# A change to a kernel

A Trainium2 kernel in Tile for eight cores. Each change is traced through the code before it is run; then its result is given, and at the end why.

## The inputs

From the reference program:

~~~python
kernel_name = 'mk_decoder_postln_d1_seqx_r4_303fdc'
~~~

The reference program's inputs, by name, type and shape, before any split over the cores:

~~~text
x: bfloat16 [32, 256, 256]
ctx_1024: bfloat16 [32, 256, 256]
L0_attn_Wq: bfloat16 [256, 256]
L0_attn_Wf: bfloat16 [256, 256]
L0_attn_Wi: bfloat16 [256, 256]
L0_attn_g_weight: bfloat16 [256]
L0_attn_Wo: bfloat16 [256, 256]
L0_xattn_w_kv: bfloat16 [256, 2048]
L0_xattn_w_q: bfloat16 [256, 1024]
L0_xattn_w_out1: bfloat16 [1024, 256]
L0_xattn_w_out2: bfloat16 [256, 256]
L0_xattn_gamma: bfloat16 [256]
L0_ffn_gate_w: bfloat16 [256, 8]
L0_ffn_gate_b: bfloat16 [8]
L0_ffn_w1: bfloat16 [8, 256, 512]
L0_ffn_b1: bfloat16 [8, 512]
L0_ffn_w2: bfloat16 [8, 512, 256]
L0_ffn_b2: bfloat16 [8, 256]
~~~

## The kernel

This version passes the check below.

~~~python
import contextlib
import numpy as np
from concourse import mybir
BF = mybir.dt.bfloat16
F32 = mybir.dt.float32
U16 = mybir.dt.uint16
I32 = mybir.dt.int32
A = mybir.ActivationFunctionType
OP = mybir.AluOpType
X = mybir.AxisListType.X
C_Q = 0.5 * 32 ** -0.5
LN_EPS = 1e-5
def input_shard_spec():
    s = (("core_a", "core_b", "hbm"), None, None)
    return {"x": s, "ctx_1024": s}
def level_masks():
    s = np.arange(32)[:, None]
    t = np.arange(32)[None, :]
    def lev(h):
        return (s // (2 * h) == t // (2 * h)) & ((s // h) % 2 == 0) & ((t // h) % 2 == 1)
    ms = [lev(1), lev(2), lev(4), lev(8) | lev(16)]
    return np.tile(np.stack(ms, axis=1).astype(np.uint16), (4, 1, 1))
def kernel(tc, ins, outs):
    nc = tc.nc
    V, S, G, T = nc.vector, nc.scalar, nc.gpsimd, nc.tensor
    out = outs[0]
    with contextlib.ExitStack() as es:
        cst = es.enter_context(tc.sbuf_pool(name="cst", bufs=1))
        wk = es.enter_context(tc.sbuf_pool(name="wk", bufs=2))
        sm = es.enter_context(tc.sbuf_pool(name="sm", bufs=4))
        ps = es.enter_context(tc.psum_pool(name="ps", bufs=1))
        body = es.enter_context(contextlib.ExitStack())
        body.enter_context(tc.block(schedule_with_timeline_sim=True))
        glst = contextlib.ExitStack()
        gl = glst.enter_context(tc.sbuf_pool(name="gl", bufs=1))
        NB = {"g": 4, "s": 2, "o": 2}
        def bank(tag, shape, dt=F32):
            return ps.tile(shape, dt, name="p" + tag, tag="p" + tag, bufs=NB[tag])
        def merge(*streams):
            live = [[t, i, t, n, g] for i, (t, n, g) in enumerate(streams)]
            while live:
                u = min(live, key=lambda u: (u[0], u[1]))
                try:
                    u[0] = u[2] + u[3] * next(u[4])
                except StopIteration:
                    live.remove(u)
        xt = cst.tile([128, 8, 256], BF, name="xt", tag="xt")
        ctx = cst.tile([128, 2050], BF, name="ctx")
        ct = ctx[:, 0:2048].rearrange("p (t d) -> p t d", d=256)
        wq1 = cst.tile([128, 2, 256], BF, name="wq1")
        wf1 = cst.tile([128, 2, 256], BF, name="wf1")
        wi1 = cst.tile([128, 2, 256], BF, name="wi1")
        wo1 = cst.tile([128, 2, 256], BF, name="wo1")
        wkv = gl.tile([128, 2, 2048], BF, name="wkv")
        wq2 = cst.tile([128, 2, 1024], BF, name="wq2")
        wu1 = cst.tile([128, 8, 256], BF, name="wu1")
        wu2 = cst.tile([128, 2, 256], BF, name="wu2")
        gw = cst.tile([128, 2], BF, name="gw")
        gam = cst.tile([128, 256], BF, name="gam")
        gtw = cst.tile([128, 2, 8], BF, name="gtw")
        gtb = cst.tile([128, 8], BF, name="gtb")
        b1r = cst.tile([32, 128], BF, name="b1r")
        b2r = cst.tile([8, 256], BF, name="b2r")
        mask = cst.tile([128, 4, 32], U16, name="mask")
        w1 = cst.tile([128, 8, 2, 512], BF, name="w1")
        w2 = cst.tile([128, 8, 4, 256], BF, name="w2")
        mt = nc.inline_tensor(level_masks().reshape(128, 128), name="lmask")
        def wload(eng, t, n):
            eng.dma_start(out=t[:], in_=ins[n].rearrange("(k p) n -> p k n", p=128))
        xs = ins["x"].rearrange("b (i p) d -> p (b i) d", p=128)
        cs = ins["ctx_1024"].rearrange("b (i p) d -> p (b i) d", p=128)
        nc.sync.dma_start(out=xt[:, 0:2], in_=xs[:, 0:2])
        wload(nc.scalar, wf1, "L0_attn_Wf")
        wload(nc.scalar, wq1, "L0_attn_Wq")
        wload(nc.sync, wi1, "L0_attn_Wi")
        nc.sync.dma_start(out=mask[:].rearrange("p a b -> p (a b)"), in_=mt[:])
        nc.sync.dma_start(out=xt[:, 2:4], in_=xs[:, 2:4])
        nc.sync.dma_start(out=ct[:, 0:4], in_=cs[:, 0:4])
        wload(nc.sync, wkv, "L0_xattn_w_kv")
        nc.sync.dma_start(out=xt[:, 4:8], in_=xs[:, 4:8])
        nc.sync.dma_start(out=ct[:, 4:8], in_=cs[:, 4:8])
        wload(nc.sync, wo1, "L0_attn_Wo")
        nc.sync.dma_start(out=gw[:], in_=ins["L0_attn_g_weight"].rearrange("(k p) -> p k", p=128))
        wload(nc.sync, wq2, "L0_xattn_w_q")
        wload(nc.sync, wu1, "L0_xattn_w_out1")
        wload(nc.sync, wu2, "L0_xattn_w_out2")
        nc.sync.dma_start(out=gam[:], in_=ins["L0_xattn_gamma"][:].partition_broadcast(128))
        wload(nc.sync, gtw, "L0_ffn_gate_w")
        nc.sync.dma_start(out=gtb[:], in_=ins["L0_ffn_gate_b"][:].partition_broadcast(128))
        nc.sync.dma_start(out=b1r[:], in_=ins["L0_ffn_b1"].rearrange("e (m p) -> (e m) p", p=128))
        nc.sync.dma_start(out=b2r[:], in_=ins["L0_ffn_b2"][:, :])
        for e in range(8):
            nc.sync.dma_start(out=w1[:, e], in_=ins["L0_ffn_w1"][e].rearrange("(k p) n -> p k n", p=128))
            nc.sync.dma_start(out=w2[:, e], in_=ins["L0_ffn_w2"][e].rearrange("(k p) n -> p k n", p=128))
        ident = cst.tile([128, 128], BF, name="ident")
        G.memset(ident[:], 0.0)
        G.affine_select(out=ident[:], in_=ident[:], compare_op=OP.not_equal, fill=1.0, base=0, pattern=[[-1, 128]], channel_multiplier=1)
        ones = cst.tile([128, 1], BF, name="ones")
        G.memset(ones[:], 1.0)
        hsel = cst.tile([128, 4], BF, name="hsel")
        i32 = cst.tile([128, 32], BF, name="i32")
        G.memset(i32[:], 0.0)
        G.memset(hsel[:], 0.0)
        for c in range(4):
            r = slice(c * 32, c * 32 + 32)
            G.memset(hsel[r, c:c + 1], 1.0)
            G.affine_select(out=i32[r], in_=i32[r], compare_op=OP.not_equal, fill=1.0, base=0, pattern=[[-1, 32]], channel_multiplier=1)
        mhalf = cst.tile([128, 8], F32, name="mhalf")
        G.memset(mhalf[:], -0.5)
        tie = cst.tile([128, 8], F32, name="tie")
        for e in range(8):
            G.memset(tie[:, e:e + 1], -e * 2.0 ** -22)
        V2 = [cst.tile([128, 4, 16, 65], BF, name=f"V2{g}") for g in range(2)]
        for g in range(2):
            G.memset(V2[g][:, :, :, 64:65], 1.0)
        kT = [cst.tile([128, 8, 512], BF, name=f"kT{g}") for g in range(2)]
        ATf = [gl.tile([128, 4, 4, 128], BF, name=f"ATf{i}") for i in range(2)]
        gwf = cst.tile([128, 2], F32, name="gwf")
        wo1g = cst.tile([128, 2, 256], BF, name="wo1g")
        b1c = cst.tile([128, 32], F32, name="b1c")
        def late_consts():
            V.tensor_copy(gwf[:], gw[:])
            for k in range(2):
                V.tensor_scalar(wo1g[:, k], wo1[:, k], gwf[:, k:k + 1], None, OP.mult)
            pb = bank("o", [128, 32], BF)
            T.transpose(pb[:], b1r[:], ident[0:32, 0:32])
            V.tensor_copy(b1c[:], pb[:])
        def rstd_of(dst, src, n):
            G.tensor_tensor(dst, src, mhalf[:, 0:n], OP.pow)
        def after(inst, anchor):
            if anchor is not None:
                dep = mybir.DependencyInfo(mybir.DependencyClass.NoSync, mybir.DependencyReason.DATA)
                tc.add_manual_dep(inst.ins, anchor.ins.name, dep, reason="queue order")
        def transposed(tag, src, dst, tt0, ntt, anchor=None):
            pt = bank(tag, [128, 2, ntt * 128], BF)
            for cb in range(2):
                for i in range(ntt):
                    after(T.transpose(pt[:, cb, i * 128:(i + 1) * 128], src[:, tt0 + i, cb * 128:(cb + 1) * 128], ident[:]), anchor)
            V.tensor_copy(dst, pt[:])
        rcp = cst.tile([128, 4, 4, 2, 4], F32, name="rcp")
        x1 = cst.tile([128, 8, 256], BF, name="x1")
        x2 = xt
        mine = ctx
        def layernorm_to(dst, y, tag, n=2):
            mv = sm.tile([128, n, 2], F32, name="mv", tag="mv" + tag)
            for i in range(n):
                st = sm.tile([128, 6], F32, name="st", tag="st" + tag)
                V.bn_stats(st[:], y(i))
                V.bn_aggr(mv[:, i], st[:])
            ve = sm.tile([128, n], F32, name="ve", tag="ve" + tag)
            V.tensor_scalar(ve[:], mv[:, :, 1], LN_EPS, None, OP.add)
            rs = sm.tile([128, n], F32, name="rs", tag="rs" + tag)
            rstd_of(rs[:], ve[:], n)
            for i in range(n):
                V.tensor_scalar(dst(i), y(i), mv[:, i, 0:1], rs[:, i:i + 1], OP.subtract, OP.mult)
        G.memset(mine[:, 2048:2050], 1.0)
        def kv_proj(g):
            cT = gl.tile([128, 2, 512], BF, name="cT")
            transposed("o", ct, cT[:], g * 4, 4)
            for hp in range(8):
                p = bank("s", [128, 512])
                for k in range(2):
                    T.matmul(p[:], wkv[:, k, hp * 128:(hp + 1) * 128], cT[:, k], start=k == 0, stop=k == 1)
                S.copy(kT[g][:, hp], p[:])
                yield (hp + 1) / 16
            for tt in range(4):
                for n in range(2):
                    p = bank("s", [128, 8, 64])
                    for k in range(2):
                        T.matmul(p[:].rearrange("p a b -> p (a b)"), cT[:, k, tt * 128:(tt + 1) * 128],
                                 wkv[:, k, 1024 + n * 512:1024 + (n + 1) * 512], start=k == 0, stop=k == 1)
                    S.copy(V2[g][:, tt, n * 8:(n + 1) * 8, 0:64], p[:])
                    yield (9 + tt * 2 + n) / 16
        def gla(g):
            N = 22
            xT = wk.tile([128, 2, 256], BF, name="xT", tag="xT", bufs=4)
            transposed("o", xt, xT[:], g * 2, 2)
            Q = gl.tile([128, 512], BF, name="Q", tag="Q", bufs=6)
            K = gl.tile([128, 512], BF, name="K", tag="K", bufs=6)
            a = gl.tile([128, 512], F32, name="a", tag="a", bufs=2)
            v = gl.tile([128, 2, 256], BF, name="v", tag="v", bufs=3)
            def project(w):
                p = bank("g", [128, 512])
                for hf in range(2):
                    for k in range(2):
                        T.matmul(p[:, hf * 256:hf * 256 + 256], w[:, k, hf * 128:(hf + 1) * 128], xT[:, k], start=k == 0, stop=k == 1)
                return p
            p = project(wf1)
            th = gl.tile([128, 512], F32, name="th", tag="th", bufs=3)
            S.activation(th[:], p[:], A.Tanh, scale=0.5)
            G.tensor_scalar(a[:], th[:], 0.5, 0.5, OP.mult, OP.add)
            V.tensor_scalar(K[:], th[:], -0.5, 0.5, OP.mult, OP.add)
            yield 1 / N
            p = project(wq1)
            tq = gl.tile([128, 512], F32, name="tq", tag="th", bufs=3)
            S.activation(tq[:], p[:], A.Tanh, scale=0.5)
            V.scalar_tensor_tensor(Q[:], tq[:], 1.0, p[:], OP.add, OP.mult)
            yield 2 / N
            p = bank("o", [128, 2, 256])
            for tt in range(2):
                for k in range(2):
                    T.matmul(p[:, tt], xT[:, k, tt * 128:(tt + 1) * 128], wi1[:, k], start=k == 0, stop=k == 1)
            S.copy(v[:], p[:])
            yield 3 / N
            AT32 = gl.tile([128, 4, 4, 32], BF, name="AT32", tag="AT32", bufs=3)
            af = ATf[g % 2]
            if g < 2:
                G.memset(af[:], 0.0)
            def pairs(p, hd, h):
                r = slice(hd * 32, hd * 32 + 32)
                for j in range(4):
                    for c in range(4):
                        t0 = j * 128 + c * 32
                        m, ta = (16, 16) if h == 16 else (32, 0)
                        T.matmul(p[c * 32:c * 32 + m, j, ta:32], K[r, t0:t0 + m], Q[r, t0 + ta:t0 + 32],
                                 start=True, stop=True, tile_position=(hd * 32, c * 32))
            def put(p, hd, li):
                V.copy_predicated(AT32[:, hd], mask[:, li].unsqueeze(1).to_broadcast([128, 4, 32]), p[:])
            def update(h, Q, K, Ah):
                n = 512 // (2 * h)
                Qn = gl.tile([128, 512], BF, name="Q", tag="Q", bufs=6)
                Kn = gl.tile([128, 512], BF, name="K", tag="K", bufs=6)
                q0, q1, k0, k1 = [u[:].rearrange("p (n two h) -> p n two h", two=2, h=h) for u in (Q, Qn, K, Kn)]
                Av = Ah.rearrange("p (n two) -> p n two", two=2)
                V.tensor_tensor(q1[:, :, 1], q0[:, :, 1], Av[:, :, 0].unsqueeze(2).to_broadcast([128, n, h]), OP.mult)
                G.tensor_tensor(k1[:, :, 0], k0[:, :, 0], Av[:, :, 1].unsqueeze(2).to_broadcast([128, n, h]), OP.mult)
                V.tensor_copy(q1[:, :, 0], q0[:, :, 0])
                S.copy(k1[:, :, 1], k0[:, :, 1])
                if h == 64:
                    return Qn, Kn, None
                A2 = gl.tile([128, n], F32, name="A2", tag=f"A{h}", bufs=2)
                G.tensor_tensor(A2[:], Av[:, :, 0], Av[:, :, 1], OP.mult)
                return Qn, Kn, A2[:]
            Qa = gl.tile([128, 512], BF, name="Q", tag="Q", bufs=6)
            W = [gl.tile([128, 512], BF, name="W", tag="W", bufs=3) for _ in range(2)]
            V.tensor_tensor(Qa[:], Q[:], a[:], OP.mult)
            V.tensor_tensor(W[0][:], Q[:], K[:], OP.mult)
            V.tensor_tensor(W[1][:, 0:511], K[:, 0:511], Qa[:, 1:512], OP.mult)
            G.memset(W[1][:, 511:512], 0.0)
            Q = Qa
            yield 4 / N
            pd = bank("g", [128, 2, 4, 4])
            for w in range(2):
                for j in range(4):
                    T.matmul(pd[:, w, :, j], W[w][:, j * 128:j * 128 + 128], hsel[:], start=True, stop=True)
            D0 = gl.tile([128, 16], BF, name="D0", tag="D0", bufs=2)
            S.copy(D0[:], pd[:, 0].rearrange("p a b -> p (a b)"))
            at32 = AT32[:].rearrange("p a b t -> p (a b) t")
            G.tensor_tensor(at32, i32[:].unsqueeze(1).to_broadcast([128, 16, 32]), D0[:].unsqueeze(2).to_broadcast([128, 16, 32]), OP.mult)
            V.copy_predicated(at32, mask[:, 0].unsqueeze(1).to_broadcast([128, 16, 32]),
                              pd[:, 1].rearrange("p a b -> p (a b)").unsqueeze(2).to_broadcast([128, 16, 32]))
            Q, K, Ah = update(1, Q, K, a[:])
            yield 5 / N
            for hd in range(4):
                p = bank("g", [128, 4, 32])
                pairs(p, hd, 2)
                put(p, hd, 1)
            Q, K, Ah = update(2, Q, K, Ah)
            yield 7 / N
            for hd in range(4):
                p = bank("g", [128, 4, 32])
                pairs(p, hd, 4)
                put(p, hd, 2)
            Q, K, Ah = update(4, Q, K, Ah)
            yield 9 / N
            pg = [bank("g", [128, 4, 32]) for _ in range(4)]
            for hd in range(4):
                pairs(pg[hd], hd, 8)
            Q, K, Ah = update(8, Q, K, Ah)
            for hd in range(4):
                pairs(pg[hd], hd, 16)
                put(pg[hd], hd, 3)
            Q, K, Ah = update(16, Q, K, Ah)
            yield 12 / N
            for c in range(4):
                r = slice(c * 32, c * 32 + 32)
                V.tensor_copy(af[r, :, :, c * 32:c * 32 + 32], AT32[r])
            yield 13 / N
            for hd in range(4):
                r = slice(hd * 32, hd * 32 + 32)
                p = bank("g", [128, 4, 32])
                for j in range(4):
                    for c in (0, 2):
                        t0 = j * 128 + c * 32
                        T.matmul(p[c * 32:c * 32 + 32, j], K[r, t0:t0 + 32], Q[r, t0 + 32:t0 + 64],
                                 start=True, stop=True, tile_position=(hd * 32, c * 32))
                for c in (0, 2):
                    r = slice(c * 32, c * 32 + 32)
                    S.copy(af[r, hd, :, (c + 1) * 32:(c + 2) * 32], p[r])
            Q, K, Ah = update(32, Q, K, Ah)
            yield 14 / N
            for hd in range(4):
                r = slice(hd * 32, hd * 32 + 32)
                p = bank("g", [64, 4, 64])
                for j in range(4):
                    t0 = j * 128
                    T.matmul(p[:, j], K[r, t0:t0 + 64], Q[r, t0 + 64:t0 + 128], start=True, stop=True, tile_position=(hd * 32, 0))
                S.copy(af[0:64, hd, :, 64:128], p[:])
            Q, K, Ah = update(64, Q, K, Ah)
            yield 15 / N
            if g == 0:
                late_consts()
            AT128 = gl.tile([128, 4, 2, 128], BF, name="AT128", tag="AT128", bufs=2)
            for hd in range(4):
                r = slice(hd * 32, hd * 32 + 32)
                p = bank("g", [128, 2, 128])
                for hf in range(2):
                    t0 = hf * 256
                    T.matmul(p[:, hf], K[r, t0:t0 + 128], Q[r, t0 + 128:t0 + 256], start=True, stop=True, tile_position=(hd * 32, 0))
                S.copy(AT128[:, hd], p[:])
            yield 16 / N
            oT = gl.tile([128, 2, 256], BF, name="oT", tag="oT", bufs=2)
            oq = gl.tile([128, 2, 256], BF, name="oq", tag="oq", bufs=1)
            p = bank("g", [128, 2, 256])
            for hf in range(2):
                def av(lo, hi, vt, rhs, start, stop):
                    for hd in range(4):
                        c0 = hf * 128 + hd * 32
                        T.matmul(p[hd * 32:hd * 32 + 32, hf, lo:hi], v[:, vt, c0:c0 + 32], rhs(hd), start=start, stop=stop,
                                 tile_position=(0, hd * 32))
                av(0, 128, 0, lambda hd: af[:, hd, hf * 2], True, True)
                av(128, 256, 1, lambda hd: af[:, hd, hf * 2 + 1], True, False)
                av(128, 256, 0, lambda hd: AT128[:, hd, hf], False, True)
            S.activation(oq[:], p[:], A.Square)
            V.tensor_copy(oT[:], p[:])
            yield 18 / N
            pss = bank("g", [128, 2])
            for i in range(2):
                for hf in range(2):
                    T.matmul(pss[:, i:i + 1], oq[:, hf, i * 128:(i + 1) * 128], ones[:], start=hf == 0, stop=hf == 1)
            ms = sm.tile([128, 2], F32, name="ms", tag="ms")
            V.tensor_scalar(ms[:], pss[:], 1.0 / 256, 1e-5 / C_Q ** 2, OP.mult, OP.add)
            rr = sm.tile([128, 2], F32, name="rr", tag="rr")
            rstd_of(rr[:], ms[:], 2)
            y = wk.tile([128, 2, 256], F32, name="y1", tag="y", bufs=2)
            p = bank("g", [128, 2, 256])
            for i in range(2):
                for hf in range(2):
                    T.matmul(p[:, i], oT[:, hf, i * 128:(i + 1) * 128], wo1g[:, hf], start=hf == 0, stop=hf == 1)
            for i in range(2):
                V.scalar_tensor_tensor(y[:, i], p[:, i], rr[:, i:i + 1], xt[:, g * 2 + i], OP.mult, OP.add)
            yield 20 / N
            layernorm_to(lambda i: x1[:, g * 2 + i], lambda i: y[:, i], "1")
            yield 1.0
        def guard():
            rv = rcp[:].rearrange("p a b c d -> p (a b c d)")
            ok = sm.tile([128, 128], F32, name="ok", tag="ok", bufs=1)
            V.tensor_scalar(ok[:], rv, 1e-20, None, OP.is_gt)
            V.scalar_tensor_tensor(ok[:], rv, 1e20, ok[:], OP.is_lt, OP.mult)
            V.tensor_reduce(mine[:, 2048:2049], ok[:], X, OP.min)
        def xattn(g, exact=False):
            N = 4 + 16 + 4
            done = 0
            kTb, V2b, bo = kT[g // 2], V2[g // 2], g % 2 * 256
            xT = wk.tile([128, 2, 256], BF, name="x1T", tag="xT", bufs=4)
            transposed("o", x1, xT[:], g * 2, 2)
            qT = wk.tile([128, 8, 256], BF, name="qT", tag="qT", bufs=2)
            for h2 in range(4):
                p = bank("s", [128, 2, 256])
                for j in range(2):
                    hp = h2 * 2 + j
                    for k in range(2):
                        T.matmul(p[:, j], wq2[:, k, hp * 128:(hp + 1) * 128], xT[:, k], start=k == 0, stop=k == 1)
                (S.copy if h2 % 2 else V.tensor_copy)(qT[:, h2 * 2:h2 * 2 + 2], p[:])
                done += 1
                yield done / N
            aT = wk.tile([128, 8, 256], BF, name="aT", tag="aT", bufs=2)
            att = [wk.tile([128, 16, 64], BF, name="att", tag="att", bufs=3) for _ in range(2)]
            for hq in range(4):
                po = [bank("o", [128, 4, 65]) for _ in range(2)]
                for h2 in range(2):
                    hp = hq * 2 + h2
                    if not exact:
                        pp = [bank("s", [128, 2, 256]) for e in range(2)]
                        for jt in range(2):
                            for e in range(2):
                                r = slice(e * 64, e * 64 + 64)
                                T.matmul(pp[e][:, jt], kTb[r, hp, bo + jt * 128:bo + jt * 128 + 128], qT[r, hp],
                                         start=True, stop=True)
                        P = []
                        for e in range(2):
                            P.append(wk.tile([128, 2, 256], BF, name="P", tag="P", bufs=4))
                            S.activation(P[e][:], pp[e][:], A.Exp, scale=0.125)
                        for e in range(2):
                            for it in range(2):
                                for jt in range(2):
                                    T.matmul(po[it][:, h2 * 2 + e], P[e][:, jt, it * 128:it * 128 + 128],
                                             V2b[:, g % 2 * 2 + jt, hp * 2 + e], start=jt == 0, stop=jt == 1)
                    for e in range(2) if exact else ():
                        r = slice(e * 64, e * 64 + 64)
                        for it in range(2):
                            pp = bank("s", [128, 256])
                            T.matmul(pp[:], qT[r, hp, it * 128:it * 128 + 128], kTb[r, hp, bo:bo + 256], start=True, stop=True)
                            mx = sm.tile([128, 1], F32, name="mx", tag="mx")
                            V.tensor_reduce(mx[:], pp[:], X, OP.max)
                            V.tensor_scalar(mx[:], mx[:], -0.125, None, OP.mult)
                            Pi = wk.tile([128, 256], BF, name="Pi", tag="P", bufs=4)
                            S.activation(Pi[:], pp[:], A.Exp, scale=0.125, bias=mx[:])
                            pt = bank("g", [128, 2, 128], BF)
                            for jt in range(2):
                                T.transpose(pt[:, jt], Pi[:, jt * 128:jt * 128 + 128], ident[:])
                            Pj = wk.tile([128, 2, 128], BF, name="Pj", tag="P", bufs=4)
                            V.tensor_copy(Pj[:], pt[:])
                            for jt in range(2):
                                T.matmul(po[it][:, h2 * 2 + e], Pj[:, jt], V2b[:, g % 2 * 2 + jt, hp * 2 + e],
                                         start=jt == 0, stop=jt == 1)
                done += 4
                for it in range(2):
                    rc = rcp[:, g, hq, it]
                    V.reciprocal(rc, po[it][:, :, 64])
                    V.tensor_tensor(att[it][:, hq * 4:hq * 4 + 4], po[it][:, :, 0:64],
                                    rc.unsqueeze(2).to_broadcast([128, 4, 64]), OP.mult)
                yield done / N
            for it in range(2):
                pt = bank("o", [128, 8, 128], BF)
                for kb in range(8):
                    T.transpose(pt[:, kb], att[it][:, kb * 2:kb * 2 + 2].rearrange("p a b -> p (a b)"), ident[:])
                V.tensor_copy(aT[:, :, it * 128:(it + 1) * 128], pt[:])
            if g == 3 and not exact:
                guard()
            done += 1
            yield done / N
            r1 = wk.tile([128, 2, 256], BF, name="r1", tag="r1", bufs=2)
            p = bank("s", [128, 2, 256])
            for m in range(2):
                for k in range(8):
                    T.matmul(p[:, m], wu1[:, k, m * 128:(m + 1) * 128], aT[:, k], start=k == 0, stop=k == 7)
            S.activation(r1[:], p[:], A.Relu)
            done += 1
            yield done / N
            y = wk.tile([128, 2, 256], F32, name="y2", tag="y", bufs=2)
            mv = sm.tile([128, 2, 2], F32, name="mv2", tag="mvx")
            ve = sm.tile([128, 2], F32, name="ve2", tag="vex")
            rs = sm.tile([128, 2], F32, name="rs2", tag="rsx")
            p = bank("o", [128, 2, 256])
            for i in range(2):
                for k in range(2):
                    T.matmul(p[:, i], r1[:, k, i * 128:(i + 1) * 128], wu2[:, k], start=k == 0, stop=k == 1)
            for i in range(2):
                st = sm.tile([128, 6], F32, name="st2", tag="stx")
                V.bn_stats(st[:], p[:, i])
                V.bn_aggr(mv[:, i], st[:])
            V.tensor_scalar(ve[:], mv[:, :, 1], 1e-5, None, OP.add)
            rstd_of(rs[:], ve[:], 2)
            for i in range(2):
                V.scalar_tensor_tensor(y[:, i], p[:, i], mv[:, i, 0:1], gam[:], OP.subtract, OP.mult)
            for i in range(2):
                V.scalar_tensor_tensor(y[:, i], y[:, i], rs[:, i:i + 1], x1[:, g * 2 + i], OP.mult, OP.add)
            layernorm_to(lambda i: x2[:, g * 2 + i], lambda i: y[:, i], "2")
            yield 1.0
        gated = {}
        spot = [None]
        def gate(g):
            xT = wk.tile([128, 2, 256], BF, name="x2T", tag="x2T", bufs=3)
            transposed("o", x2, xT[:], g * 2, 2, spot[0] if g == 3 else None)
            pl = bank("o", [128, 2, 8])
            for i in range(2):
                for k in range(2):
                    T.matmul(pl[:, i], xT[:, k, i * 128:(i + 1) * 128], gtw[:, k], start=k == 0, stop=k == 1)
            lg, lt, t8, ex, mk = [sm.tile([128, 2, 8], F32, name=n, tag=n) for n in ("lg", "lt", "t8", "ex", "mk")]
            sd = sm.tile([128, 2], F32, name="sd", tag="sd")
            w = sm.tile([128, 2, 8], F32, name="w", tag="w")
            wb = sm.tile([128, 2, 8], BF, name="wb", tag="wb")
            V.tensor_tensor(lg[:], pl[:], gtb[:].unsqueeze(1).to_broadcast([128, 2, 8]), OP.add)
            V.tensor_tensor(lt[:], lg[:], tie[:].unsqueeze(1).to_broadcast([128, 2, 8]), OP.add)
            for i in range(2):
                V.max(t8[:, i], lt[:, i])
            V.tensor_tensor(ex[:], lg[:], t8[:, :, 0:1].to_broadcast([128, 2, 8]), OP.subtract)
            S.activation(ex[:], ex[:], A.Exp)
            V.tensor_tensor(mk[:], lt[:], t8[:, :, 1:2].to_broadcast([128, 2, 8]), OP.is_ge)
            V.tensor_reduce(sd[:], ex[:], X, OP.add)
            V.reciprocal(sd[:], sd[:])
            V.tensor_tensor(ex[:], ex[:], mk[:], OP.mult)
            V.tensor_tensor(w[:], ex[:], sd[:].unsqueeze(2).to_broadcast([128, 2, 8]), OP.mult)
            V.tensor_copy(wb[:], w[:])
            pw = bank("o", [8, 2, 128], BF)
            for i in range(2):
                T.transpose(pw[:, i], wb[:, i], ident[:])
            wT = sm.tile([8, 2, 128], BF, name="wT", tag="wT")
            V.tensor_copy(wT[:], pw[:])
            gated[g] = xT, w, wT
            yield 1.0
        def moe(g):
            xT, w, wT = gated[g]
            acc = wk.tile([128, 2, 256], F32, name="acc", tag="acc", bufs=2)
            p = bank("o", [128, 2, 256])
            for i in range(2):
                T.matmul(p[:, i], wT[:, i], b2r[:], start=True, stop=True)
            V.tensor_tensor(acc[:], p[:], x2[:, g * 2:g * 2 + 2], OP.add)
            yield 0.02
            for e in range(8):
                hT = wk.tile([128, 4, 256], BF, name="hT", tag="hT", bufs=2)
                for m in range(4):
                    p = bank("g", [128, 256])
                    for k in range(2):
                        T.matmul(p[:], w1[:, e, k, m * 128:(m + 1) * 128], xT[:, k], start=k == 0, stop=k == 1)
                    bias = b1c[:, e * 4 + m:e * 4 + m + 1]
                    if m % 2 == 0:
                        S.activation(hT[:, m], p[:], A.Relu, bias=bias)
                    else:
                        V.tensor_scalar(hT[:, m], p[:], bias, 0.0, OP.add, OP.max)
                    yield 0.02 + 0.98 * (e * 6 + m + 1) / 48
                p = bank("so"[e % 2] if g == 3 else "g", [128, 2, 256])
                for i in range(2):
                    for k in range(4):
                        spot[0] = T.matmul(p[:, i], hT[:, k, i * 128:(i + 1) * 128], w2[:, e, k], start=k == 0, stop=k == 3)
                for i in range(2):
                    V.scalar_tensor_tensor(acc[:, i], p[:, i], w[:, i, e:e + 1], acc[:, i], OP.mult, OP.add)
                if e == 7:
                    layernorm_to(lambda i: mine[:, (g * 2 + i) * 256:(g * 2 + i + 1) * 256], lambda i: acc[:, i], "3")
                yield 0.02 + 0.98 * (e + 1) / 8
        merge((0, 30, gla(0)), (4, 24, kv_proj(0)), (10, 34, gla(1)), (22, 36, gla(2)), (28.1, 24, kv_proj(1)), (34, 36, gla(3)),
              (33, 18, xattn(0)), (46, 18, xattn(1)), (52, 1, gate(0)), (54, 28, moe(0)), (60, 20, xattn(2)), (65, 1, gate(1)),
              (72, 20, xattn(3)), (82, 26, moe(1)), (83, 1, gate(2)), (100, 1, gate(3)))
        glst.close()
        spans = [(0, 4), (4, 2), (6, 2)]
        evp = body.enter_context(tc.sbuf_pool(name="evp", bufs=1))
        width = [n * 256 for _, n in spans]
        width[-1] += 2
        every = [evp.tile([128, 8, w], BF, name=f"every{q}") for q, w in enumerate(width)]
        ov = out.rearrange("(r b) (i p) d -> p r (b i) d", r=8, p=128)
        def finish_stage():
            with tc.collective(replica_groups=[list(range(8))], shared_outs=[t[:] for t in every], sems=len(spans)) as cc:
                def ship(q):
                    c0 = spans[q][0] * 256
                    cc.remote_dma_broadcast_einops(every[q][:], mine[:, c0:c0 + width[q]], remote_sem=cc.sems[q], repeat="R p f -> S p R f")
                def land(q):
                    lo, n = spans[q]
                    cc.wait_inc(cc.sems[q], 16, acquire=[every[q][:]])
                    for t in range(n):
                        nc.sync.dma_start(out=ov[:, :, lo + t], in_=every[q][:, :, t * 256:(t + 1) * 256])
                ship(0)
                land(0)
                merge((0, 1, moe(2)))
                ship(1)
                merge((0, 1, moe(3)))
                ship(2)
                for q in range(1, len(spans)):
                    land(q)
        finish_stage()
        okm = sm.tile([128, 1], BF, name="okm", tag="okm", bufs=1)
        V.tensor_reduce(okm[:], every[-1][:, :, width[-1] - 2], X, OP.min)
        pk = bank("o", [1, 1])
        T.matmul(pk[:], okm[:], ones[:], start=True, stop=True)
        flag = sm.tile([1, 1], I32, name="flag", tag="flag", bufs=1)
        V.tensor_scalar(flag[:], pk[:], 127.5, None, OP.is_lt)
        unsafe = nc.values_load(flag[:], min_val=0, max_val=1)
        with tc.If(unsafe > 0, preferred_fallthrough_block=False):
            spot[0] = None
            for g in range(4):
                merge((0, 1, xattn(g, True)))
                merge((0, 1, gate(g)))
                if g < 2:
                    merge((0, 1, moe(g)))
            finish_stage()
~~~

## The check

Each version is built for the chip and then run in the instruction-level simulator with its race detector on. The run must end, and the outputs must be finite and agree with the reference within bounds. A version can fail by a data race, a semaphore race, a deadlock, NaN or inf, wrong values, a read of memory that it has not written, or a refusal by the build. The simulator fills memory that was never written with NaN and refuses most reads of bytes that still belong to an earlier tile. Tile gives a tile its slot at its first write; tiles of one tag take their slots in the order in which the code first writes them, while other ready work may be reordered; a deadlock over slots is found when the kernel is built.

## Change 1, to the kernel above

~~~diff
--- before.py
+++ after.py
@@ -364,8 +364,8 @@
                 (S.copy if h2 % 2 else V.tensor_copy)(qT[:, h2 * 2:h2 * 2 + 2], p[:])
                 done += 1
                 yield done / N
-            aT = wk.tile([128, 8, 256], BF, name="aT", tag="aT", bufs=2)
-            att = [wk.tile([128, 16, 64], BF, name="att", tag="att", bufs=3) for _ in range(2)]
+            aT = wk.tile([128, 8, 256], BF, name="aT", tag="aT", bufs=1)
+            att = [wk.tile([128, 16, 64], BF, name="att", tag="att", bufs=4) for _ in range(2)]
             for hq in range(4):
                 po = [bank("o", [128, 4, 65]) for _ in range(2)]
                 for h2 in range(2):
@@ -509,9 +509,9 @@
                 if e == 7:
                     layernorm_to(lambda i: mine[:, (g * 2 + i) * 256:(g * 2 + i + 1) * 256], lambda i: acc[:, i], "3")
                 yield 0.02 + 0.98 * (e + 1) / 8
-        merge((0, 30, gla(0)), (4, 24, kv_proj(0)), (10, 34, gla(1)), (22, 36, gla(2)), (28.1, 24, kv_proj(1)), (34, 36, gla(3)),
-              (33, 18, xattn(0)), (46, 18, xattn(1)), (52, 1, gate(0)), (54, 28, moe(0)), (60, 20, xattn(2)), (65, 1, gate(1)),
-              (72, 20, xattn(3)), (82, 26, moe(1)), (83, 1, gate(2)), (100, 1, gate(3)))
+        merge((0, 30, gla(0)), (4, 24, kv_proj(0)), (6, 34, gla(1)), (16, 36, gla(2)), (28.1, 24, kv_proj(1)), (26, 38, gla(3)),
+              (33, 22, xattn(0)), (44, 22, xattn(1)), (55, 1, gate(0)), (57, 28, moe(0)), (55, 22, xattn(2)), (66.5, 1, gate(1)),
+              (66, 22, xattn(3)), (78, 1, gate(2)), (85, 28, moe(1)), (92, 1, gate(3)))
         glst.close()
         spans = [(0, 4), (4, 2), (6, 2)]
         evp = body.enter_context(tc.sbuf_pool(name="evp", bufs=1))
~~~

### Trace

1. Hunk 1: in `xattn`, tag `aT` of pool `wk` goes from 2 slots to 1 and tag `att` from 3 to 4. Hunk 2: the start times or lengths of `gla(1)`, `gla(2)`, `gla(3)`, all `xattn`, `gate`, `moe(0)` and `moe(1)` change in `merge`, and `gate(2)` now precedes `moe(1)` in the list. This alters emission order, hence liveness in every tag and which write precedes which read in code.

2. Space. `aT` is 8·256·2 = 4096 B per partition and gives one up. `att` is 16·64·2 = 2048 B and gains one. The net is −2048 B, so space closes.

3. Times. `u[0] = u[2] + u[3] * next(u[4])` makes the code after a yield f run at t0 + n·f. `gla` stages k/22:
   - `gla(0)`: k3 4.1, k4 5.5, k12 16.4, k15 20.5, k16 21.8, k18 24.5, k20 27.3.
   - `gla(1)`: k0 6, k2 9.1, k4 12.2, k12 24.5, k15 29.2, k16 30.7, k20 36.9.
   - `gla(2)`: k0 16, k2 19.3, k4 22.5, k12 35.6, k15 40.5, k16 42.2, k20 48.7.
   - `gla(3)`: k0 26, k2 29.5, k4 32.9, k12 46.7, k15 51.9, k16 53.6, k20 60.5.
   - `xattn` k/24, starts 33, 44, 55, 66: last piece (k22) 53.2, 64.2, 75.2, 86.2.

4. Does any reader get emitted before its writer? `x1` is written at 27.3, 36.9, 48.7, 60.5, and `xattn` starts at 33, 44, 55, 66. `kv_proj(0)` runs its last piece at 26.5, before `kTb` is read at 36.7. `kv_proj(1)` ends at 50.6, before `xattn(2)` at 55. `x2` is complete at 53.2, 64.2, 75.2, 86.2, against gates at 55, 66.5, 78, 92. `moe(0)` at 57 and `moe(1)` at 85 find `gated[g]`. All are in order.

5. Shared constants and aliases. `late_consts()` runs at 20.5 and `gla(1)` reads `wo1g` at 33.8. `ATf[0]` is last read by `gla(0)` at 21.8 and rewritten by `gla(2)` from 35.6. `ATf[1]` is read at 30.7 and rewritten at 46.7. `x2 = xt`: `xattn(0)` overwrites slices 0–1 at 53.2, after the residual read at 24.5. `mine = ctx`: `moe(0)` writes near 84, and `ct` is last read at 28.1.

6. Can a `gl` tag run out with three streams open? `v` (3 slots) lives k2 to k16: 2.7–21.8, 9.1–30.7, 19.3–42.2, 29.5–53.6. Three live at 19.3–21.8 and three at 29.5–30.7, never four. `Q` and `K` have at most three streams holding one each, plus one new tile inside `update`: 4 of 6. `AT32` (k4–k12) peaks at 2 of 3. `a` (k0–k4) and `W` (k3–k4) never overlap between streams. `oq`, one slot, lives k16–k18: 21.8–24.5, 30.7–33.8, 42.2–45.5, 53.6–57.1, disjoint. `cT`, one slot: the second begins at 28.1, after 26.5.

7. `wk` tags. `att` lives from k4 to k20: 36.7–51.3, 47.7–62.3, 58.7–73.3, 69.7–84.3. At most two streams overlap, two tiles each: 4 of 4. `aT` is written at k20 and last read by `wu1` at k21: 51.3–52.3, 62.3–63.3, 73.3–74.3, 84.3–85.3, so one slot suffices. `qT` (k0–k16) peaks at 2 of 2, for example 44–47.7. `y` peaks at 1 of 2. `x2T`: `gate(0)`, `gate(1)`, `gate(2)` are live at 78, three of 3. `moe(0)` reads its last `xT` near 83.3, so `gate(3)` at 92 makes three again. `w` and `wT` hold four of 4.

8. PSUM. Every `bank(...)` tile is written and drained between two yields. Peaks inside a piece are four of `g` (`pg`), two of `o` (`po`), two of `s` (`pp`), matching `NB`. Each `pairs` bank keeps one row tile `hd*32`, untouched here. Interleaving therefore adds no hold.

9. Could the build still find a slot cycle? In emission order every tag fits, so the oldest unissued instruction can always get its slot. The anchor of `gate(3)`, `spot[0]`, is a `moe(1)` matmul emitted after 87.8 and before 92, so its edge points backwards in code and adds no cycle.

10. Guard and ending. `guard()` runs at 84.3; `xattn(2)` wrote its last `rcp` at 69.7. `merge` drains `moe(1)` before `ship(0)`. The exact branch runs `xattn` singly, so one `aT` slot holds there too.

11. Forecast: a pass. The riskiest place is the full `att` and single `aT`, closed by the 11-unit spacing of the `xattn` starts against a k4–k20 life of 14.7. `v` and `x2T`, full but never over, come next.

Verdict before the run: it passes the check (chance of passing: 91 in 100).

### Result

The version passed the check.

## Why change 1 passed

A near version deadlocked:

~~~text
concourse.bass_interp.DeadlockException: Deadlock detected!
Tile att_3492 (needed by I-3534, InstTensorTensor from kernel.py::411) is waiting for a slot of tag 'att' (without tag= or offset=, a tile's tag is its name) of pool 'wk' (bufs=3); all of that tag's slots are held by att_3073, att_3074, att_3491.
Tile po_3605 (needed by I-3606, InstMatmult from kernel.py::417) is waiting for a slot of tag 'po' (without tag= or offset=, a tile's tag is its name) of pool 'ps' (bufs=2); all of that tag's slots are held by po_3494, po_3564.
[cut]
~~~

From that version to this one:

~~~diff
--- before.py
+++ after.py
@@ -365,6 +365,6 @@
                 done += 1
                 yield done / N
-            aT = wk.tile([128, 8, 256], BF, name="aT", tag="aT", bufs=2)
-            att = [wk.tile([128, 16, 64], BF, name="att", tag="att", bufs=3) for _ in range(2)]
+            aT = wk.tile([128, 8, 256], BF, name="aT", tag="aT", bufs=1)
+            att = [wk.tile([128, 16, 64], BF, name="att", tag="att", bufs=4) for _ in range(2)]
             for hq in range(4):
                 po = [bank("o", [128, 4, 65]) for _ in range(2)]
~~~

The rule comes from the message and the check's text: a tile takes its slot at its first write, and a tag with no free slot makes that write wait.

Most fragile is `att = [wk.tile([128, 16, 64], BF, name="att", tag="att", bufs=4) for _ in range(2)]`. `xattn` starts at 33, 44, 55 and 66 with length 22. Both `att` tiles are first written after yield 4/24 and last read after 20/24: 36.7–51.3 for `xattn(0)`, 47.7–62.3 for `xattn(1)`. From 47.7 to 51.3 code order needs four tiles; a third stream, started at 55, first writes its `att` tiles only at 58.7.

The near version, with `bufs=3`, shows that shortage: `att_3073`, `att_3074` and `att_3491` hold every slot while `att_3492` waits, likely two tiles of one stream and one of the next. The blocked `V.tensor_tensor` into `att_3492` keeps its `po` bank undrained. The older stream likely needs `po` banks to finish and free its `att` tiles, and `po_3605` waits for one; the message names no streams.

The single `aT` holds because its lives, 51.3–52.3, 62.3–63.3, 73.3–74.3 and 84.3–85.3, are disjoint. Net space falls by 2048 B.

On a chip. No chip run of this version is shown, and a pass in the simulator leaves that open.

The trace in hindsight. The forecast was right. Step 7 decided it: two overlapping streams, two `att` tiles each, 4 of 4; the near version's deadlock at three slots confirms that count.

One statement in step 7 is false: "`w` and `wT` hold four of 4". `w` of `gate(0)` is last read by `moe(0)` near 83.9, before `gate(3)` at 92, so at most three are live. `wT` is read only at the start of each `moe` (57, 85), so at most two are live.

Step 9's "every tag fits" outran the counts: `xT`, `oT`, `AT128`, `P` and the `A` tags were not added up. The pass settles those for the build. It also settles the `gate(3)` anchor, the order of `x2` writes and the single `aT` slot.

To carry over. When start times in an interleaving of generators move, recount for each tag the tiles live from first write to last read across overlapping streams, and compare with `bufs`. A stream that takes two tiles counts twice.
